# A change to a kernel

A Trainium2 kernel in raw Bass. Each change is traced through the code before it is run; then its result is given, and at the end why.

## The inputs

From the reference program:

~~~python
kernel_name = 'mk_gps_d2_gnn_r16_015d8a'
~~~

The reference program's inputs, by name, type and shape:

~~~text
x: float32 [6250, 256]
src: int32 [100000]
dst: int32 [100000]
edge_weight: float32 [100000]
L0_gnn_W1: float32 [256, 512]
L0_gnn_b1: float32 [512]
L0_gnn_W2: float32 [512, 256]
L0_gnn_b2: float32 [256]
L0_mix_Wq: float32 [256, 256]
L0_mix_Wk: float32 [256, 256]
L0_mix_Wv: float32 [256, 256]
L0_mix_Wm: float32 [256, 256]
L0_mix_W1: float32 [512, 512]
L0_mix_W2: float32 [512, 256]
L0_mix_g1: float32 [256]
L0_mix_b1: float32 [256]
L0_mix_g2: float32 [256]
L0_mix_b2: float32 [256]
L0_ffn_router_w: float32 [32, 256]
L0_ffn_router_b: float32 [32]
L0_ffn_W1: float32 [32, 256, 64]
L0_ffn_b1: float32 [32, 64]
L0_ffn_W2: float32 [32, 64, 256]
L0_ffn_b2: float32 [32, 256]
L1_gnn_weight: float32 [256, 256]
L1_mix_Wq: float32 [4, 256, 256]
L1_mix_Wk: float32 [4, 256, 256]
L1_mix_Wv: float32 [4, 256, 256]
L1_mix_Wo: float32 [4, 256, 256]
L1_mix_bo: float32 [4, 256]
L1_mix_ln1_g: float32 [4, 256]
L1_mix_ln1_b: float32 [4, 256]
L1_mix_W1: float32 [4, 256, 1024]
L1_mix_b1: float32 [4, 1024]
L1_mix_W2: float32 [4, 1024, 256]
L1_mix_b2: float32 [4, 256]
L1_mix_ln2_g: float32 [4, 256]
L1_mix_ln2_b: float32 [4, 256]
L1_ffn_router_w1: float32 [256, 128]
L1_ffn_router_b1: float32 [128]
L1_ffn_router_w2: float32 [128, 6]
L1_ffn_router_b2: float32 [6]
L1_ffn_expert_w1: float32 [6, 256, 256]
L1_ffn_expert_b1: float32 [6, 256]
L1_ffn_expert_w2: float32 [6, 256, 256]
L1_ffn_expert_b2: float32 [6, 256]
L1_ffn_expert_w3: float32 [6, 256, 256]
L1_ffn_expert_b3: float32 [6, 256]
~~~

## The kernel

This version passes the check below. Parts that the changes do not touch are left out, as marked.

~~~python
from contextlib import ExitStack
import concourse.bass as bass
from concourse import mybir
from concourse.alu_op_type import AluOpType as ALU
F32 = mybir.dt.float32
BF16 = mybir.dt.bfloat16
I32 = mybir.dt.int32
U32 = mybir.dt.uint32
ACT = mybir.ActivationFunctionType
AX = mybir.AxisListType
N, D, E = 6250, 256, 100000
T = 125
NT = N // T
CH = 2 * T
NC = N // CH
NP = (NC + 1) // 2
# ... lines 17 to 27 left out
LAYERS = 4
NEXP, HEXP = 32, 64
NEXP1 = 6
EPS = 1e-5
# ... lines 32 to 35 left out
GUESS = 0x5F3759DF
# ... lines 37 to 46 left out
KINDS = {
    "A0": dict(pe=["zT", "k", "v", "q", "ctx"], act=["zT", "v", "kexp", "qexp"],
               dve=ahead(*LN, "z") + ["kmin", "qmin", "k", "q", "ctx"]),
    "B0": dict(pe=["qT", "msg", "mT", "h0", "h1", "out"], act=["qT", "mT", "h0", "h1"],
               dve=LN + ["m"] + ahead("prod", "den", "deneps", "denrec", "q") + ["ox", "or"]
               + ["o" + x for x in LN] + ["oz", "og", "r"]),
    "A1": dict(pe=[], act=[], dve=[]),
    "B1": dict(pe=["zT", "h0", "h1", "h2", "o0", "h3"] + ahead("att") + ["o1", "o2", "out"],
               act=["zT", "h0", "h1", "h2", "h3"],
               dve=ahead("att", "bo", *LN, "z") + ["out", "b2", "nstats", "nmean", "ntake"]),
}
# ... lines 58 to 63 stand in the diff
assert UNITS * NC >= NG and UNITS == 18
def named(now, *names):
    return [(x, now) for x in names]
C0_PE = (named(0, "h0") + named(1, "hT") + named(0, "h1") + named(1, "a0") + named(0, "o0", "h2") + named(1, "a1")
         + named(0, "o1", "h3") + named(1, "g") + named(0, "o2", "h4", "o3", "h5") + named(1, "zT")
         + named(0, "o4", "h6") + named(1, "logit") + named(0, "o5", "h7") + named(1, "oneT") + named(0, "o6", "out"))
# ... lines 70 to 87 left out
A1_PE = (named(0, "k.0", "k.1") + named(-1, "qT.0", "qT.1") + named(0, "q.0", "q.1", "kT.0", "kT.1")
         + named(1, "zT.0", "zT.1") + named(0, "ctx"))
A1_ACT = (named(0, "drop", "kexp.0", "kexp.1") + named(-1, "qT.0", "qT.1") + named(0, "kT.0", "kT.1")
          + named(1, "zT.0", "zT.1") + named(0, "qexp.0", "qexp.1"))
A1_DVE = (named(0, "kmax.0", "kmax.1", "runmax", "negmax", "drop") + named(1, "z.0", "z.1")
          + named(0, "qmax.0", "qmax.1", "keep", "qsub.0", "qsub.1", "qsum.0", "qsum.1", "qrec.0", "qrec.1",
                  "q.0", "q.1", "ctx"))
def slots_of(j):
    return () if not 0 <= j < NP else (0, 1) if 4 * j + 2 < NT else (0,)
def len_of(j):
    return len(slots_of(j))
class Steps:
    def __init__(self, sem, names, total=NC, base=0):
        self.sem, self.count, self.made = sem, {}, base
        n = base
        for j in range(-2, total + 1):
            for name, later in names:
                if 0 <= j + later < total and not (name[-2:] == ".1" and len(slots_of(j + later)) == 1):
# ... lines 106 to 108 left out
    def done(self, name, j):
        return self.sem, self.count[name, j]
    def add(self, name, j):
        self.made += 1
        assert self.count[name, j] == self.made, (name, j)
        return self.sem, 1
    def end(self):
        return self.sem, self.last
TURNS = {f"B1.{n}": 4 for n in range(1, LAYERS)}
TURNS_FROM = {"B1.1": NP - 2}
# ... lines 119 to 122 left out
LAST_TURNS = TURNS[f"B1.{LAYERS - 1}"] - (_turns - NS // RING)
assert 0 <= LAST_TURNS <= TURNS[f"B1.{LAYERS - 1}"]
GROUPS = RING // 2
def turns(phase, i):
    if phase not in TURNS:
        return 0, 0
    if phase in TURNS_FROM and (not isinstance(i, int) or i < TURNS_FROM[phase]):
        return 0, 0
    if isinstance(i, int) and i == NP - 1 and phase == f"B1.{LAYERS - 1}":
# ... lines 132 to 138 left out
        self.phase, self.next, self.begun = None, 0, 0
        at = 0
        for phase in PHASES:
# ... lines 142 to 147 left out
    def done(self, phase, stage, i, s=1):
        names, early = self.names[phase], self.ahead[phase]
        if stage in early:
            if first(i):
                return self.sem, self.base[phase] + 2 * early.index(stage) + s + 1
            i = i - 1
        at = self.base[phase] + 2 * len(early) + 2 * names.index(stage) + s + 1
        return self.sem, i * (2 * len(names)) + at
    def add(self, phase, stage, slots, s=None):
        names, early = self.names[phase], self.ahead[phase]
        n = 2 if s is None else 3 - len(slots)
        if self.phase != phase:
            self.phase, self.next, self.begun = phase, 0, 0
        if self.begun < 2 * len(early):
            assert early[self.begun // 2] == stage, stage
            self.begun += n
            return self.sem, n
        skipped = 0
        if stage not in early and len(slots) == 1:
            while names[self.next // 2] in early:
                self.next += 2
                skipped += 2
        assert names[self.next // 2] == stage and (self.next % 2 if s else not self.next % 2), stage
        self.next += n
        if stage not in early and len(slots) == 1 and set(names[self.next // 2:]) <= set(early):
            skipped += 2 * len(names) - self.next
            self.next = 2 * len(names)
        self.next %= 2 * len(names)
        return self.sem, n + skipped
# ... lines 177 to 181 left out
    def done(self, phase, i, s):
        before = self.phases.index(phase) * (NP - s)
        return self.sems[s], 16 * i + 16 * (before + 1)
# ... lines 185 to 192 left out
def pairs_next(engine, begin, body):
    begin(0, (0, 1))
# ... lines 195 to 219 left out
def build(nc, a, out):
    ctx = ExitStack()
    with ctx:
        def sb(name, shape, dt=F32):
            return ctx.enter_context(nc.sbuf_tensor("sb_" + name, shape, dt))
        def sem(name):
            return ctx.enter_context(nc.semaphore(name))
# ... lines 227 to 237 left out
        SUM = [x[0:T, :].rearrange("p (t n) -> p t n", n=D + 1) for x in (state_all, free_all)]
        XM = SUM[0][:, :, 0:D]
        MVA = sb("MVA", [T, NT, 2])
# ... lines 241 to 255 left out
        blocks = sb("blocks", [128, 128])
# ... lines 257 to 274 left out
        DG, DY, DT = (sb(n, [T, NT]) for n in ("DG", "DY", "DT"))
# ... lines 276 to 282 left out
        col_at, at = {}, 0
# ... lines 284 to 306 left out
        bank = [ctx.enter_context(nc.psum_tensor(f"bank{n}", [128, 512], F32)) for n in range(8)]
# ... lines 308 to 330 left out
        ZA = [x.rearrange("p (s t n) -> p s t n", s=2, t=2) for x in
# ... lines 332 to 396 left out
        pe_done = Stages(sem("psum_filled"), "pe")
# ... lines 398 to 431 left out
        a1_pe, a1_act, a1_dve = [], [], []
        for made_so_far, name, names in ((a1_pe, "pe", A1_PE), (a1_act, "act", A1_ACT), (a1_dve, "dve", A1_DVE)):
            a1_sem = sem("a1_" + name)
            for n in range(LAYERS):
                made_so_far.append(Steps(a1_sem, names, NP, made_so_far[-1].last if n else 0))
        norm_step = sem("norm_step")
# ... lines 438 to 441 left out
        weights_loaded = {p: sem("weights_" + p.replace(".", "_")) for p in PHASES}
        weights_loaded["C0a"], weights_loaded["C0b"] = sem("weights_C0a"), sem("weights_C0b")
        for n in ("gnn1", "exp_up", "exp_rest"):
            weights_loaded[n] = sem("weights_" + n)
        weight_loads = {}
# ... lines 447 to 469 left out
        def wait(engine, mark):
            engine.wait_ge(*mark)
        def hold(engine):
            engine.nop(nofuse=True)
        def enter(engine, phase):
            for stages in (pe_done, act_done, dve_done):
                if phase != "A0":
                    wait(engine, stages.all(phase))
            for t in ALL_TRANSFERS:
                for mark in t.all(phase):
                    if mark[1]:
                        wait(engine, mark)
            if kind(phase) == "B1":
                for of_layers in (a1_pe, a1_act, a1_dve):
                    wait(engine, of_layers[int(phase[3:])].end())
            if phase == "A1.0":
                for steps_done in (c0_pe, c0_act, c0_dve):
                    wait(engine, steps_done.end())
                for sems in (x2_stored, xn1_stored):
                    for j in (NC - 2, NC - 1):
                        wait(engine, moved(sems, j))
# ... lines 491 to 499 left out
        def enter_c0(engine):
            for stages in (pe_done, act_done, dve_done):
                wait(engine, stages.all("A1.0"))
# ... lines 503 to 543 left out
        def _(sp):
            def load(phase, *moves):
                for dst, source in moves:
                    sp.dma_start(dst, source).then_inc(weights_loaded[phase], 16)
# ... lines 548 to 594 left out
            def load_b0(i, slots):
                for s in slots:
                    if not first(i):
                        wait(sp, pe_done.done("B0", "qT", i - 1, s))
                    sp.dma_start(QT[s], tiles(q0_d)[:, bass.ds(4 * i + 2 * s, 2), :])\
                        .then_inc(q_loaded.sems[s], 16)
                for s in slots:
                    if not first(i):
                        wait(sp, pe_done.done("B0", "h1", i - 1, s))
# ... lines 604 to 660 left out
            for n in range(LAYERS):
# ... lines 662 to 670 left out
                def load_for_next(n=n):
                    wait(sp, context(f"A1.{n}", "cleared"))
# ... lines 673 to 677 left out
                def load_b1(i, slots, phase=f"B1.{n}"):
                    for s in slots:
                        if not first(i):
                            wait(sp, pe_done.done(phase, "att", i - 1, s))
# ... lines 682 to 699 left out
            for j in range(NP):
# ... lines 701 to 703 left out
                for n in range(2 * j, min(2 * j + 2, 2 * NEXP1)):
                    dst, source = expert(1 + n // NEXP1, n % NEXP1)
                    sp.dma_start(dst, source).then_inc(weights_loaded["exp_rest"], 16)
# ... lines 707 to 731 left out
            for j in range(NC):
                sp.wait_ge(gate_added, 5 * (j + 1))
                sp.dma_start(tiles(out)[:, 2 * j:2 * j + 2, :], XM[:, 2 * j:2 * j + 2, :]).then_inc(out_stored, 16)
            sp.wait_ge(out_stored, 16 * NC)
        @block.gpsimd
        def _(pool):
# ... lines 738 to 765 left out
            made(nc.gpsimd.memset(blocks[:], 0.0))
            made(nc.gpsimd.memset(CTX[:], 0.0))
            pool.wait_ge(consts_made, 15)
            for h in range(4):
                made(nc.gpsimd.memset(blocks[32 * h:32 * h + 32, 32 * h:32 * h + 32], 1.0))
# ... lines 771 to 799 left out
            wait(pool, pe_done.all("A1.0"))
            wait(pool, dve_done.all("A1.0"))
# ... lines 802 to 856 left out
        def _(act):
# ... lines 858 to 864 left out
            def body_a0(i, slots):
                for s in slots:
                    wait(act, pe_done.done("A0", "zT", i, s))
# ... lines 868 to 870 left out
                for s in slots:
                    wait(act, pe_done.done("A0", "v", i, s))
# ... lines 873 to 894 left out
            enter(act, "B0")
            def body_b0(i, slots):
                for s in slots:
                    wait(act, pe_done.done("B0", "qT", i, s))
                    move(QF[s], pfeat(PC[s])).then_inc(*act_done.add("B0", "qT", slots, s))
                for s in slots:
                    wait(act, pe_done.done("B0", "mT", i, s))
# ... lines 902 to 905 left out
                for h, P in enumerate((PB, PC)):
                    for s in slots:
                        wait(act, pe_done.done("B0", f"h{h}", i, s))
# ... lines 909 to 946 left out
            for n in range(LAYERS):
                def body_a1(j, n=n, phase=f"A1.{n}"):
                    if 0 <= j < NP:
                        wait(act, a1_dve[n].done("drop", j))
                        move(AL[:], AL[:], ACT.Exp, scale=SCALE).then_inc(*a1_act[n].add("drop", j))
                    for s in slots_of(j):
                        for k in range(2):
                            ins = move(PF[s][:, k, :], pfeat(PB[s])[:, k, :], ACT.Exp,
                                       bias=NEG[:, k:k + 1], scale=SCALE)
                        ins.then_inc(*a1_act[n].add(f"kexp.{s}", j))
                    for s in slots_of(j - 1):
                        wait(act, a1_pe[n].done(f"qT.{s}", j - 1))
                        if j >= 2:
                            wait(act, q_stored.done(phase, j - 2, s))
                        move(QF[s], pfeat(PC[s])).then_inc(*a1_act[n].add(f"qT.{s}", j - 1))
                    for s in slots_of(j):
                        wait(act, a1_pe[n].done(f"kT.{s}", j))
                        move(KT[s], ptok(PB[s])).then_inc(*a1_act[n].add(f"kT.{s}", j))
                    for s in slots_of(j + 1):
                        wait(act, a1_pe[n].done(f"zT.{s}", j + 1))
                        for k in range(2):
                            ins = move(FT[s][:, k, :], pfeat(PSUMS[s])[:, k, :], ACT.Identity,
                                       bias=col("ln1_b", 2 * n + k), scale=col("ln1_g", 2 * n + k))
                        ins.then_inc(*a1_act[n].add(f"zT.{s}", j + 1))
# ... lines 971 to 978 stand in the diff
                def body_b1(i, slots, phase=f"B1.{n}", n=n):
                    for s in slots:
                        wait(act, pe_done.done(phase, "zT", i, s))
                        for k in range(2):
                            ins = move(FT[s][:, k, :], pfeat(PB[s])[:, k, :], ACT.Identity,
                                       bias=col("ln2_b", 2 * n + k), scale=col("ln2_g", 2 * n + k))
                        ins.then_inc(*act_done.add(phase, "zT", slots, s))
                    for p in range(4):
                        for s in slots:
                            wait(act, pe_done.done(phase, f"h{p}", i, s))
                            for b in range(2):
                                ins = move(HT[:, s, 2 * p + b, :], pfeat((PB, PC)[p % 2][s])[:, b, :], ACT.Gelu,
                                           bias=col("up_b", 8 * n + 2 * p + b))
                            ins.then_inc(*act_done.add(phase, f"h{p}", slots, s))
                pairs(act, body_b1)
            enter_c1(act)
            def body_c1(j):
                if j + 2 < NP:
                    wait(act, c1_pe.done("hT", j + 2))
                    for s in (slots_of(j + 2)):
# ... lines 999 to 1006 left out
                if 0 <= j + 1 < NP:
                    wait(act, c1_pe.done("zT", j + 1))
                    for s in (slots_of(j + 1)):
# ... lines 1010 to 1012 left out
                    for s in (slots_of(j + 1)):
# ... lines 1014 to 1041 left out
        def _(dve):
            def self_wait(phase, stage, i, s=1):
                wait(dve, dve_done.done(phase, stage, i, s))
            def rsqrt(v, y, t, half_bits, mark):
                mark(1, nc.vector.tensor_scalar(y.bitcast(I32), v.bitcast(I32), 1, None, ALU.arith_shift_right))
                mark(2, nc.vector.tensor_scalar(v, v, -0.5, None, ALU.mult))
                mark(3, nc.vector.tensor_scalar(y.bitcast(I32), y.bitcast(I32), -1, half_bits, ALU.mult, ALU.add))
                for n in range(3):
                    mark(4 + 3 * n, nc.vector.tensor_tensor(t, y, y, ALU.mult))
                    mark(5 + 3 * n, nc.vector.tensor_tensor(t, t, v, ALU.mult))
                    mark(6 + 3 * n, nc.vector.scalar_tensor_tensor(y, t, 1.5, y, ALU.add, ALU.mult))
            def norm(phase, i, slots, source, pre="", ready=None):
# ... lines 1054 to 1056 left out
                for s in slots:
                    if ready:
                        ready(s)
# ... lines 1060 to 1072 left out
                def mark(k, ins):
                    ins.then_inc(*dve_done.add(phase, pre + RSQRT[k], slots))
                    self_wait(phase, pre + RSQRT[k], i)
                mark(0, nc.vector.tensor_scalar(v, MV[:, 0:n, :, 1], EPS, None, ALU.add))
                rsqrt(v, y, t, GUESS, mark)
            def normed(s, dst, x, t):
                return nc.vector.tensor_scalar(dst[:, t, :], x[:, t, :], MV[:, s, t, 0:1], RY[:, s, t:t + 1],
                                               ALU.subtract, ALU.mult)
            def state(i, s):
                return XM[:, bass.ds(4 * i + 2 * s, 2), :]
# ... lines 1083 to 1103 left out
            def blocks_of_keys(step, key):
                step(nc.vector.tensor_copy(keyf, key))
                step(nc.vector.tensor_scalar(blk, keyf, float((T - 1) / 2), 1.0 / T, ALU.subtract, ALU.mult))
                step(nc.vector.tensor_scalar(blk, blk, ROUND, ROUND, ALU.add, ALU.subtract))
            def halves_of_blocks(step):
                step(nc.vector.tensor_scalar(half, blk, 0.5, 0.5, ALU.subtract, ALU.mult))
                step(nc.vector.tensor_scalar(half, half, ROUND, ROUND, ALU.add, ALU.subtract))
# ... lines 1111 to 1142 left out
            def decode_counts(step):
# ... lines 1144 to 1146 left out
                step(nc.vector.tensor_scalar(second_of, both_of, *HIGH, ALU.subtract, ALU.mult))
                step(nc.vector.tensor_scalar(second_of, second_of, ROUND, ROUND, ALU.add, ALU.subtract))
                step(nc.vector.scalar_tensor_tensor(first_of, second_of, -SECOND, both_of, ALU.mult, ALU.add))
            def slots_placed(step, e, columns):
                at, slot = (x[:, columns] for x in (start, lane))
                step(nc.vector.tensor_scalar(slot, at, 63.5, 1.0 / 128, ALU.subtract, ALU.mult))
                step(nc.vector.tensor_scalar(slot, slot, ROUND, ROUND, ALU.add, ALU.subtract))
# ... lines 1154 to 1156 left out
            def sort_first_strips():
# ... lines 1158 to 1161 left out
                for n in range(STRIPS):
                    columns = slice(STRIP * n, STRIP * (n + 1))
# ... lines 1164 to 1175 left out
            def sort_first_rest():
                columns = slice(FIRST_COLUMNS, EC)
# ... lines 1178 to 1181 left out
                def after(*marks):
                    dve.wait_ge(sort_step, max([FIRST_REST] + [done[x] for x in marks if x in done]))
                def mark(ins, *of):
                    ins.then_inc(sort_step, 1)
                    done[of] = FIRST_REST + len(done) + 1
                for b in range(NT + 2):
                    if b < NT:
                        after(("copy", b - 4))
                        mark(nc.vector.tensor_scalar(masks[b % 4], blk[:, columns], iota_b[:, b:b + 1], None, ALU.is_equal),
                             "is", b)
                    if 0 <= b - 1 < NT:
                        after(("is", b - 1), ("copy", b - 3))
# ... lines 1194 to 1196 left out
                    if 0 <= b - 2:
                        after(("scan", b - 2), ("copy", b - 3))
# ... lines 1199 to 1213 left out
            def sort_decode(e):
# ... lines 1215 to 1217 left out
                step(nc.vector.tensor_scalar(is_b, rank, *HIGH, ALU.subtract, ALU.mult))
                step(nc.vector.tensor_scalar(is_b, is_b, ROUND, ROUND, ALU.add, ALU.subtract))
                step(nc.vector.scalar_tensor_tensor(rank, is_b, -SECOND, rank, ALU.mult, ALU.add))
                step(nc.vector.tensor_tensor(is_b, is_b, rank, ALU.subtract))
# ... lines 1222 to 1286 left out
            def begin_a0(i, slots):
                norm("A0", i, slots, lambda s: XC[s], ready=lambda s: wait(dve, x_loaded.done("A0", i, s)))
                for s in slots:
                    if not first(i):
                        wait(dve, pe_done.done("A0", "zT", i - 1, s))
# ... lines 1292 to 1294 left out
            def body_a0(i, slots, after):
# ... lines 1296 to 1298 left out
                for s in slots:
                    wait(dve, pe_done.done("A0", "k", i, s))
                    nc.vector.tensor_scalar(KT[s], ptok(PB[s]), 0.0, None, ALU.min)\
                        .then_inc(*dve_done.add("A0", "kmin", slots, s))
                for s in slots:
                    wait(dve, pe_done.done("A0", "q", i, s))
# ... lines 1305 to 1313 left out
                for s in slots:
                    wait(dve, pe_done.done("A0", "ctx", i, s))
                    if s == 1:
                        self_wait("A0", "ctx", i, 0)
                    elif not first(i):
                        self_wait("A0", "ctx", i - 1, 1)
                    nc.vector.tensor_tensor(CTX[:], CTX[:], PB[s][:, :].rearrange("p (k n) -> p k n", k=2)[:, :, 0:129],
                                            ALU.add).then_inc(*dve_done.add("A0", "ctx", slots, s))
                rank_beside(i, 1)
            pairs_next(dve, begin_a0, body_a0)
            self_wait("A0", "ctx", NP - 1)
            def make_context(phase):
# ... lines 1326 to 1342 left out
                wait(dve, context(phase, "ready"))
# ... lines 1344 to 1349 left out
            enter(dve, "B0")
            dve.wait_ge(weights_loaded["B0"], weight_loads["B0"])
            nc.vector.tensor_tensor(rowB[:], rowB[:], rowC, ALU.add).then_inc(degree_step, 1)
            dve.wait_ge(degree_step, 1)
            def begin_b0(i, slots):
                for s in slots:
                    wait(dve, q_loaded.done("B0", i, s))
                    if not first(i):
                        wait(dve, pe_done.done("B0", "mT", i - 1, s))
# ... lines 1359 to 1375 left out
            def body_b0(i, slots, after):
                norm("B0", i, slots, lambda s: ptok(PB[s]), ready=lambda s: wait(dve, pe_done.done("B0", "msg", i, s)))
# ... lines 1378 to 1380 left out
                if after:
                    begin_b0(i + 1, after)
# ... lines 1383 to 1395 left out
                norm("B0", i, slots, lambda s: ptok(PA[s]), "o",
                     ready=lambda s: wait(dve, pe_done.done("B0", "out", i, s)))
# ... lines 1398 to 1438 left out
            def add_sums(phase, i, slots):
                for s in slots:
                    wait(dve, z_loaded.done(phase, i, s))
                    if not first(i):
                        wait(dve, pe_done.done(phase, "hT", i - 1, s))
                    nc.vector.tensor_tensor(KT[s], ZT[s], SUM[1][:, bass.ds(4 * i + 2 * s, 2), 0:D], ALU.add)\
                        .then_inc(*dve_done.add(phase, "h", slots, s))
            def take_records(e):
# ... lines 1447 to 1453 left out
                step(nc.vector.tensor_scalar(row_of[:], word, 62.0, 1.0 / 128, ALU.subtract, ALU.mult))
                step(nc.vector.tensor_scalar(row_of[:], row_of[:], ROUND, ROUND, ALU.add, ALU.subtract))
# ... lines 1456 to 1470 left out
            def of_block(b):
                return XM[:, bass.ds(b, 1), :].rearrange("p u n -> p (u n)")
# ... lines 1473 to 1483 left out
            def scale_c0(pre, j):
                s = j % 2
                def mark(k, ins):
                    ins.then_inc(*c0_dve.add(pre + RSQRT[k], j))
                    wait(dve, c0_dve.done(pre + RSQRT[k], j))
                mark(0, nc.vector.tensor_scalar(RV[:, s, :], MV[:, s, :, 1], EPS, None, ALU.add))
                rsqrt(RV[:, s, :], RY[:, s, :], RT[:, s, :], GUESS, mark)
            def normed_c0(s, t, dst, x):
                return nc.vector.tensor_scalar(dst, x, MV[:, s, t, 0:1], RY[:, s, t:t + 1], ALU.subtract, ALU.mult)
            def body_c0(j):
# ... lines 1494 to 1530 left out
                if ends:
# ... lines 1532 to 1541 left out
                    for t in range(2):
                        ins = nc.vector.tensor_copy(MVA[:, bass.ds(was[t], 1), :], MV[:, s, t:t + 1, :])
# ... lines 1544 to 1589 left out
                    nc.vector.tensor_scalar(OHM[:, s, :], PC[0][0:NEXP, 0:CH], -1.0, None, ALU.add)\
                        .then_inc(*c0_dve.add("mask", c))
                units(8)
            take_records(0)
            for g in range(LEAD):
                make_one_hots(g)
# ... lines 1596 to 1601 stand in the diff
                        wait(dve, a1_dve[n].done(stage, i))
                    slots = slots_of(j)
                    for s in slots:
                        wait(dve, a1_pe[n].done(f"k.{s}", j))
                        nc.vector.tensor_reduce(KM[:, s, :], pfeat(PB[s]), AX.X, ALU.max)\
                            .then_inc(*a1_dve[n].add(f"kmax.{s}", j))
                    if slots:
                        after(f"kmax.{slots[-1]}")
# ... lines 1610 to 1613 left out
                        ins.then_inc(*a1_dve[n].add("runmax", j))
                        after("runmax")
                        if j:
                            wait(dve, a1_act[n].done("kexp.1", j - 1))
                            after("ctx", j - 1)
                        nc.vector.tensor_scalar(NEG[:], NM[:], -SCALE, None, ALU.mult)\
# ... lines 1620 to 1633 stand in the diff
                            .then_inc(*a1_dve[n].add(f"qmax.{s}", j))
                    if slots:
                        after("drop")
                        nc.vector.tensor_copy(RUN[:], NM[:]).then_inc(*a1_dve[n].add("keep", j))
                    for s in slots:
                        after(f"qmax.{s}")
                        if j:
                            wait(dve, a1_pe[n].done(f"qT.{s}", j - 1))
                        nc.vector.tensor_tensor(heads(QT[s]), heads(ptok(PA[s])), per_head(s), ALU.subtract)\
                            .then_inc(*a1_dve[n].add(f"qsub.{s}", j))
                    for s in slots:
                        wait(dve, a1_act[n].done(f"qexp.{s}", j))
                        nc.vector.tensor_reduce(DN[:, s, :], heads(QT[s]), AX.X, ALU.add)\
                            .then_inc(*a1_dve[n].add(f"qsum.{s}", j))
                    for s in slots:
                        after(f"qsum.{s}")
                        nc.vector.reciprocal(DN[:, s, :], DN[:, s, :]).then_inc(*a1_dve[n].add(f"qrec.{s}", j))
                    for s in slots:
                        after(f"qrec.{s}")
                        nc.vector.tensor_tensor(heads(QT[s]), heads(QT[s]), per_head(s), ALU.mult)\
                            .then_inc(*a1_dve[n].add(f"q.{s}", j))
                    if slots:
                        wait(dve, a1_pe[n].done("ctx", j))
                        wait(dve, a1_act[n].done("drop", j))
                        if j:
                            after("ctx", j - 1)
                        for k in range(2):
                            if j:
                                ins = nc.vector.scalar_tensor_tensor(CTXA[:, k, :], CTXA[:, k, :], AL[:, k:k + 1],
                                                                     PC[k][:, 0:D + 1], ALU.mult, ALU.add)
# ... lines 1664 to 1683 stand in the diff
                enter(dve, f"B1.{n}")
                dve.wait_ge(weights_loaded[f"B1.{n}"], weight_loads[f"B1.{n}"])
                def begin_b1(i, slots, phase=f"B1.{n}"):
                    for s in slots:
                        wait(dve, pe_done.done(phase, "att", i, s))
                        nc.vector.tensor_tensor(state(i, s), state(i, s), ptok(PB[s]), ALU.add)\
# ... lines 1690 to 1693 left out
                            .then_inc(*dve_done.add(phase, "bo", slots, s))
                    norm(phase, i, slots, lambda s: state(i, s),
                         ready=lambda s: (self_wait(phase, "bo", i, s), hold(dve)))
                    for s in slots:
                        if not first(i):
                            wait(dve, pe_done.done(phase, "zT", i - 1, s))
# ... lines 1700 to 1706 stand in the diff
                        one_hots_beside(phase, i, 0)
                    add_groups_beside(phase, i, 0, 0, 4)
                    one_hots_beside(phase, i, 1)
                    add_groups_beside(phase, i, 1, 0, 4)
                    one_hots_beside(phase, i, 2)
                    add_groups_beside(phase, i, 2, 0, 4)
                    one_hots_beside(phase, i, 3)
                    add_groups_beside(phase, i, 3, 0, 2)
# ... lines 1715 to 1720 stand in the diff
                            .then_inc(*dve_done.add(phase, "out", slots, s))
                    for s in slots:
                        self_wait(phase, "out", i, s)
                        nc.vector.tensor_tensor(state(i, s), state(i, s), both(rowB[:]), ALU.add)\
                            .then_inc(*dve_done.add(phase, "b2", slots, s))
                    if phase == f"B1.{LAYERS - 1}":
# ... lines 1727 to 1745 left out
                    for s in slots:
                        self_wait(phase, "nmean", i, s)
                        nc.vector.tensor_copy(MVA[:, bass.ds(4 * i + 2 * s, 2), :], MV[:, s, :, :])\
                            .then_inc(*dve_done.add(phase, "ntake", slots, s))
                pairs_next(dve, begin_b1, body_b1)
            enter_c1(dve)
            count = [1]
            def mark(k, ins):
                ins.then_inc(degree_step, 1)
                count[0] += 1
                dve.wait_ge(degree_step, count[0])
            degrees = SUM[1][:, :, D:D + 1].rearrange("p t u -> p (t u)")
            mark(0, nc.vector.tensor_scalar(DG[:], degrees, 1.0, None, ALU.max))
            rsqrt(DG[:], DY[:], DT[:], GUESS, mark)
# ... lines 1760 to 1777 left out
            def body_c1(j):
# ... lines 1779 to 1784 left out
                if 0 <= j + 1 < NP:
                    wait(dve, c1_pe.done("gnn", j + 1))
                    for t in range(r):
                        ins = nc.vector.scalar_tensor_tensor(XM[:, ch + t, :], ptok(PB[t // 2])[:, t % 2, :],
                                                             DY[:, ch + t:ch + t + 1], XM[:, ch + t, :],
# ... lines 1790 to 1792 left out
                    for t in range(r):
                        ins = nc.vector.bn_stats(STAT4[:, t, :], XM[:, ch + t, :])
# ... lines 1795 to 1799 left out
                if j >= 0:
# ... lines 1801 to 1805 left out
                    made("lsub", nc.vector.tensor_tensor(lg, lg, wide(LM4[:, 0:n], NEXP1), ALU.subtract))
                if 0 <= j + 1 < NP:
                    def norm_mark(k, ins):
                        made(RSQRT[k], ins, j + 1)
                    norm_mark(0, nc.vector.tensor_scalar(RV4[:, 0:r], MV4[:, 0:r, 1], EPS, None, ALU.add))
                    rsqrt(RV4[:, 0:r], RY4[:, 0:r], RT4[:, 0:r], GUESS, norm_mark)
                if j >= 0:
# ... lines 1813 to 1829 left out
                    made("gdif", nc.vector.tensor_tensor(GD4[:, 0:n], MX4[:, 0:n, 1], MX4[:, 0:n, 0], ALU.subtract))
                if 0 <= j + 1 < NP:
                    if j + 1 >= ZN:
                        wait(dve, (z_scattered[(j + 1) % ZN], 64 * sum(len_of(i) for i in range((j + 1) % ZN, j + 1, ZN))))
                    for t in range(r):
                        ins = nc.vector.tensor_scalar(ZR[(j + 1) % ZN][t // 2][:, t % 2, :], XM[:, ch + t, :],
                                                      MV4[:, t, 0:1], RY4[:, t:t + 1], ALU.subtract, ALU.mult)
# ... lines 1837 to 1843 left out
                    made("at", nc.vector.tensor_tensor(
                        AT[:, 0:n], PSUMS[1][0:T, 0:8 * n].rearrange("p (t e) -> p t e", t=n),
                        CAPS.rearrange("p (u e) -> p u e", u=1).to_broadcast([T, n, 8]), ALU.add))
# ... lines 1847 to 1851 left out
                    made("add", nc.vector.tensor_reduce(ADD, PAIR[:, 0:n].rearrange("p t e -> p e t"), AX.X, ALU.add))
# ... lines 1853 to 1867 left out
            step("whole", nc.vector.tensor_scalar(tilesT, tilesT, ROUND, ROUND, ALU.add, ALU.subtract))
# ... lines 1869 to 1875 left out
            step("done", nc.vector.tensor_scalar(ended, iota_t[0:NEXP1, 0:NX], endedT[0:NEXP1, :], None, ALU.is_ge))
# ... lines 1877 to 1880 left out
            step("rel", nc.vector.tensor_tensor(tile_in, tile_in, START, ALU.subtract))
# ... lines 1882 to 1885 left out
            def place_results():
# ... lines 1887 to 1891 left out
                place(nc.vector.scalar_tensor_tensor(shift, PSUMS[1][0:T, 192:192 + NEXP1], float(TILE),
                                                     CAPS[:, 0:NEXP1], ALU.mult, ALU.subtract))
# ... lines 1894 to 1901 left out
            for name in ("exp_up", "exp_rest"):
                dve.wait_ge(weights_loaded[name], weight_loads[name])
# ... lines 1904 to 1943 left out
            for j in range(NC):
                dve.wait_ge(bias_made, j + 1)
                nc.vector.tensor_tensor(XM[:, 2 * j:2 * j + 2, :], XM[:, 2 * j:2 * j + 2, :], ptok(BIASED[j % 4]), ALU.add)\
# ... lines 1947 to 1949 left out
                for k in range(2):
                    for t in range(2):
                        if k:
                            dve.wait_ge(gate_added, 5 * j + 2 + t)
                        x = XM[:, 2 * j + t, :]
# ... lines 1955 to 1957 left out
        def _(pe):
# ... lines 1959 to 1964 left out
            def tokens(dst, source, w, k0=0, k1=2, begin=True, end=True):
                for k in range(k0, k1):
                    for t in range(2):
                        ins = nc.tensor.matmul(dst[:, t, :], source[:, k, T * t:T * t + T], w[:, k, :],
                                               start=(begin and k == k0 and t == 0), stop=(end and k == k1 - 1),
# ... lines 1970 to 2018 left out
            def begin(phase):
                if phase != "A0":
                    enter(pe, phase)
                pe.wait_ge(weights_loaded[phase], weight_loads[phase])
# ... lines 2023 to 2031 left out
            begin("A0")
            pe.wait_ge(consts_turned, 3)
            def body_a0(i, slots):
                for s in slots:
# ... lines 2036 to 2038 left out
                    turn_tok(pfeat(PA[s]), ZT[s]).then_inc(*pe_done.add("A0", "zT", slots, s))
                for s in slots:
                    wait(pe, act_done.done("A0", "zT", i, s))
                    if not first(i):
                        wait(pe, dve_done.done("A0", "ctx", i - 1, s))
                    tokens(ptok(PB[s]), FT[s], wk).then_inc(*pe_done.add("A0", "k", slots, s))
                for s in slots:
                    if not first(i):
                        wait(pe, act_done.done("A0", "v", i - 1, s))
                    tokens(ptok(PC[s]), FT[s], wv).then_inc(*pe_done.add("A0", "v", slots, s))
                for s in slots:
                    tokens(ptok(PA[s]), FT[s], wq).then_inc(*pe_done.add("A0", "q", slots, s))
                for s in slots:
                    wait(pe, dve_done.done("A0", "k", i, s))
                    wait(pe, act_done.done("A0", "v", i, s))
                    add_context(PB[s], s).then_inc(*pe_done.add("A0", "ctx", slots, s))
# ... lines 2055 to 2061 left out
            def make_context(phase, w):
# ... lines 2063 to 2072 left out
                else:
                    wait(pe, context(phase, "normed"))
                    wait(pe, a1_act[int(phase[3:])].end())
                    wait(pe, a1_dve[int(phase[3:])].end())
# ... lines 2077 to 2092 left out
            pe.wait_ge(weights_loaded["B0"], weight_loads["B0"])
            make_context("A0", w0_m)
            sort_counts(1)
            begin("B0")
            wait(pe, context("A0", "cleared"))
            def body_b0(i, slots):
                for s in slots:
# ... lines 2100 to 2102 left out
                    turn_tok(pfeat(PC[s]), QT[s]).then_inc(*pe_done.add("B0", "qT", slots, s))
                for s in slots:
                    wait(pe, act_done.done("B0", "qT", i, s))
                    tokens(ptok(PB[s]), QF[s], MM).then_inc(*pe_done.add("B0", "msg", slots, s))
                for s in slots:
# ... lines 2108 to 2110 left out
                    turn_tok(pfeat(PA[s]), TM[s]).then_inc(*pe_done.add("B0", "mT", slots, s))
                for h, P in enumerate((PB, PC)):
                    for s in slots:
# ... lines 2114 to 2116 left out
                        hidden(pfeat(P[s]), w0_mix1, 2 * h, ((FT[s], 0), (QF[s], 2)))\
                            .then_inc(*pe_done.add("B0", f"h{h}", slots, s))
                for s in slots:
                    wait(pe, act_done.done("B0", "h1", i, s))
                    tokens(ptok(PA[s]), HT[:, s], w0_mix2, 0, 4).then_inc(*pe_done.add("B0", "out", slots, s))
# ... lines 2122 to 2124 left out
            pe.wait_ge(weights_loaded["C0a"], weight_loads["C0a"])
            def body_c0(j):
# ... lines 2127 to 2202 left out
                if j == 0:
                    pe.wait_ge(consts_made, 22)
                    pe.wait_ge(weights_loaded["C0b"], weight_loads["C0b"])
# ... lines 2206 to 2246 left out
            for j in range(-2, NC):
                body_c0(j)
            for n in range(LAYERS):
                def body_a1(j, n=n):
                    for s in slots_of(j):
                        wait(pe, a1_act[n].done(f"zT.{s}", j))
# ... lines 2253 to 2258 stand in the diff
                        turn_tok(pfeat(PC[s]), QT[s]).then_inc(*a1_pe[n].add(f"qT.{s}", j - 1))
                    for s in slots_of(j):
                        if j:
                            wait(pe, a1_dve[n].done(f"qsub.{s}", j - 1))
                        tokens(ptok(PA[s]), FT[s], wq).then_inc(*a1_pe[n].add(f"q.{s}", j))
                    for s in slots_of(j):
                        wait(pe, a1_act[n].done(f"kexp.{s}", j))
                        for t in range(2):
                            for k in range(2):
                                ins = nc.tensor.transpose(ptok(PB[s])[:, t, 128 * k:128 * k + 128],
                                                          PF[s][:, k, T * t:T * t + T], ident[:])
                        ins.then_inc(*a1_pe[n].add(f"kT.{s}", j))
                    for s in slots_of(j + 1):
                        wait(pe, a1_dve[n].done(f"z.{s}", j + 1))
                        if j >= 0:
                            wait(pe, a1_act[n].done(f"zT.{s}", j))
                        turn_tok(pfeat(PSUMS[s]), ZA[(j + 1) % 2][:, s, :, :]).then_inc(*a1_pe[n].add(f"zT.{s}", j + 1))
                    slots = slots_of(j)
                    if slots:
                        wait(pe, a1_act[n].done(f"kT.{slots[-1]}", j))
                        for s in slots_of(j - 1):
                            wait(pe, a1_act[n].done(f"qT.{s}", j - 1))
                        for k in range(2):
                            for s in slots:
                                for t in range(2):
                                    ins = nc.tensor.matmul(PC[k][:, 0:D + 1], KT[s][:, t, 128 * k:128 * k + 128],
# ... lines 2285 to 2292 stand in the diff
                wait(pe, context(f"A1.{n}", "cleared"))
                def begin_b1(i, slots, phase=f"B1.{n}"):
                    for s in slots:
                        wait(pe, q_loaded.done(phase, i, s))
                        if not first(i):
                            wait(pe, act_done.done(phase, "h2", i - 1, s))
                        tokens(ptok(PB[s]), QF[s], MM).then_inc(*pe_done.add(phase, "att", slots, s))
                def body_b1(i, slots, after, phase=f"B1.{n}", begin_next=begin_b1):
                    for s in slots:
                        wait(pe, dve_done.done(phase, "z", i, s))
                        turn_tok(pfeat(PB[s]), ZT[s]).then_inc(*pe_done.add(phase, "zT", slots, s))
                    def up(p):
                        for s in slots:
                            if p == 0:
                                wait(pe, act_done.done(phase, "zT", i, s))
                            elif p == 1 and not first(i):
                                wait(pe, act_done.done(phase, "h3", i - 1, s))
                            elif p >= 2:
                                wait(pe, act_done.done(phase, f"h{p - 2}", i, s))
                            hidden(pfeat((PB, PC)[p % 2][s]), w1_up, 2 * p, ((FT[s], 0),))\
                                .then_inc(*pe_done.add(phase, f"h{p}", slots, s))
                    def down(p, stage):
                        for s in slots:
                            wait(pe, act_done.done(phase, f"h{p}", i, s))
                            if p == 0 and not first(i):
                                wait(pe, dve_done.done(phase, "out", i - 1, s))
                            tokens(ptok(PA[s]), HT[:, s], w1_down, 2 * p, 2 * p + 2, p == 0, p == 3)\
                                .then_inc(*pe_done.add(phase, stage, slots, s))
                    sum_groups_beside(phase, i, 0, 0, 2)
                    up(0)
                    sum_groups_beside(phase, i, 0, 2, 4)
                    up(1)
                    sum_groups_beside(phase, i, 1, 0, 2)
                    up(2)
                    sum_groups_beside(phase, i, 1, 2, 4)
                    down(0, "o0")
                    sum_groups_beside(phase, i, 2, 0, 2)
                    up(3)
                    sum_groups_beside(phase, i, 2, 2, 4)
                    if after:
                        begin_next(i + 1, after)
                    sum_groups_beside(phase, i, 3, 0, 2)
                    down(1, "o1")
                    down(2, "o2")
                    sum_groups_beside(phase, i, 3, 2, 4)
                    down(3, "out")
                pairs_next(pe, begin_b1, body_b1)
            enter_c1(pe)
            pe.wait_ge(weights_loaded["gnn1"], weight_loads["gnn1"])
            pe.wait_ge(routing_cleared, 2)
            def body_c1(j):
                if j + 2 < NP:
                    for s in (slots_of(j + 2)):
# ... lines 2346 to 2357 left out
                    for s in (slots_of(j + 2)):
# ... lines 2359 to 2370 left out
                if 0 <= j + 1 < NP:
                    wait(pe, c1_dve.done("z", j + 1))
                    for s in (slots_of(j + 1)):
# ... lines 2374 to 2376 left out
                    for s in (slots_of(j + 1)):
# ... lines 2378 to 2382 left out
                    for s in (slots_of(j + 1)):
# ... lines 2384 to 2403 left out
            for name in ("exp_up", "exp_rest"):
                pe.wait_ge(weights_loaded[name], weight_loads[name])
# ... lines 2406 to 2490 left out
~~~

## The check

Each version is built for the chip and then run in the instruction-level simulator with its race detector on. The run must end, and the outputs must be finite and agree with the reference within bounds. A version can fail by a data race, a semaphore race, a deadlock, NaN or inf, wrong values, a read of memory that it has not written, or a refusal by the build. The simulator fills memory that was never written with NaN and refuses most reads of bytes that still belong to an earlier tile. The race detector takes semaphore waits and drains, with what follows from them, as order. Queue order serves between TensorE's matmuls and transposes, except in the row-tile case below; on another engine it does not order a compute instruction's write after an earlier compute instruction's read, whatever the distance. It also counts as data races, when nothing orders them, two engines on one PSUM bank and 32-partition quadrant, reads included; two matmuls from different row tiles of one tiling mode into one bank and quadrant; and two Pool instructions in which different Q7 cores both read or both write the same 16 partitions, the cores being counted from each operand's start partition. A wait on an engine's compute instruction covers its earlier compute instructions. Most reads of SBUF or PSUM bytes last written under another tensor's name are refused, padding included.

## Change 1, to the kernel above

~~~diff
--- before.py
+++ after.py
@@ -58,6 +58,7 @@
 KINDS[f"B1.{LAYERS - 1}"] = KINDS["B1"] | dict(dve=ahead("att", "bo", *LN, "z") + ["out", "b2", "xa"])
 PHASES = ["A0", "B0"] + [x for n in range(LAYERS) for x in (f"A1.{n}", f"B1.{n}")]
 LEAD = 4
+NORM_STEPS = 28
 PACED = 0
 FLYING = 4
 UNITS = 2 * ((NG + 2 * NC - 1) // (2 * NC))
@@ -971,8 +972,12 @@
                     for s in slots_of(j):
                         wait(act, a1_dve[n].done(f"qsub.{s}", j))
                         move(QT[s], QT[s], ACT.Exp, scale=SCALE).then_inc(*a1_act[n].add(f"qexp.{s}", j))
-                enter(act, f"A1.{n}")
-                for j in range(-1, NP + 1):
+                if not n:
+                    enter(act, f"A1.{n}")
+                body_a1(-1)
+                if n:
+                    enter(act, f"A1.{n}")
+                for j in range(NP + 1):
                     body_a1(j)
                 make_context(f"A1.{n}")
                 enter(act, f"B1.{n}")
@@ -1596,6 +1601,28 @@
             for j in range(-2, NC + 1):
                 body_c0(j)
             enter(dve, "A1.0")
+            def norms_of(n, first_block, blocks, ready=lambda: None):
+                norm_marks = [NORM_STEPS * n + (0 if first_block == 0 else 15)]
+                at = slice(first_block, first_block + blocks)
+                def mark(k, ins):
+                    ins.then_inc(norm_step, 1)
+                    norm_marks[0] += 1
+                    dve.wait_ge(norm_step, norm_marks[0])
+                if first_block == 0:
+                    for x in ZA:
+                        mark(0, nc.vector.memset(x[:, :, :, D:D + 1], 1.0))
+                ready()
+                mark(0, nc.vector.tensor_scalar(DG[:, at], MVA[:, at, 1], EPS, None, ALU.add))
+                rsqrt(DG[:, at], DY[:, at], DT[:, at], GUESS, mark)
+            def normed_a1(j, n):
+                for s in slots_of(j + 1):
+                    if j >= 1:
+                        wait(dve, a1_pe[n].done("ctx", j - 1))
+                    for t in range(2):
+                        b = 4 * (j + 1) + 2 * s + t
+                        ins = nc.vector.tensor_scalar(ZA[(j + 1) % 2][:, s, t, 0:D], XM[:, b, :], MVA[:, b, 0:1],
+                                                      DY[:, b:b + 1], ALU.subtract, ALU.mult)
+                    ins.then_inc(*a1_dve[n].add(f"z.{s}", j + 1))
             for n in range(LAYERS):
                 def body_a1(j, n=n):
                     def after(stage, i=j):
@@ -1620,14 +1647,7 @@
                             .then_inc(*a1_dve[n].add("negmax", j))
                         nc.vector.tensor_tensor(AL[:], RUN[:], NM[:], ALU.subtract)\
                             .then_inc(*a1_dve[n].add("drop", j))
-                    for s in slots_of(j + 1):
-                        if j >= 1:
-                            wait(dve, a1_pe[n].done("ctx", j - 1))
-                        for t in range(2):
-                            b = 4 * (j + 1) + 2 * s + t
-                            ins = nc.vector.tensor_scalar(ZA[(j + 1) % 2][:, s, t, 0:D], XM[:, b, :], MVA[:, b, 0:1],
-                                                          DY[:, b:b + 1], ALU.subtract, ALU.mult)
-                        ins.then_inc(*a1_dve[n].add(f"z.{s}", j + 1))
+                    normed_a1(j, n)
                     for s in slots:
                         wait(dve, a1_pe[n].done(f"q.{s}", j))
                         nc.vector.tensor_reduce(DN[:, s, :], heads(ptok(PA[s])), AX.X, ALU.max)\
@@ -1664,20 +1684,13 @@
                             else:
                                 ins = nc.vector.tensor_copy(CTXA[:, k, :], PC[k][:, 0:D + 1])
                         ins.then_inc(*a1_dve[n].add("ctx", j))
-                def norms_of_all(n=n):
-                    made_so_far = [15 * n]
-                    def mark(k, ins):
-                        ins.then_inc(norm_step, 1)
-                        made_so_far[0] += 1
-                        dve.wait_ge(norm_step, made_so_far[0])
-                    for x in ZA:
-                        mark(0, nc.vector.memset(x[:, :, :, D:D + 1], 1.0))
-                    mark(0, nc.vector.tensor_scalar(DG[:], MVA[:, :, 1], EPS, None, ALU.add))
-                    rsqrt(DG[:], DY[:], DT[:], GUESS, mark)
                 if n:
                     enter(dve, f"A1.{n}")
-                norms_of_all()
-                for j in range(-1, NP + 1):
+                    norms_of(n, 4 * (NP - 1), 2)
+                else:
+                    norms_of(n, 0, NT)
+                    body_a1(-1)
+                for j in range(NP + 1):
                     body_a1(j)
                 wait(dve, a1_dve[n].end())
                 make_context(f"A1.{n}")
@@ -1700,7 +1713,7 @@
                         normed(s, ZT[s], state(i, s), 0)
                         normed(s, ZT[s], state(i, s), 1).then_inc(*dve_done.add(phase, "z", slots, s))
                     one_hots_beside(phase, i, 0)
-                def body_b1(i, slots, after, phase=f"B1.{n}", begin=begin_b1):
+                def body_b1(i, slots, after, phase=f"B1.{n}", begin=begin_b1, n=n):
                     if phase in TURNS_FROM and isinstance(i, int) and i == TURNS_FROM[phase]:
                         dve.wait_ge(sums_zeroed, 1)
                         take_records(1)
@@ -1715,6 +1728,10 @@
                     if after:
                         begin(i + 1, after)
                     add_groups_beside(phase, i, 3, 2, 4)
+                    if not after and slots == (0,) and phase != f"B1.{LAYERS - 1}":
+                        norms_of(n + 1, 0, 4 * (NP - 1),
+                                 lambda: (self_wait(phase, "ntake", i - 1), wait(dve, pe_done.done(phase, "out", i - 1))))
+                        normed_a1(-1, n + 1)
                     for s in slots:
                         wait(dve, pe_done.done(phase, "out", i, s))
                         nc.vector.tensor_tensor(state(i, s), state(i, s), ptok(PA[s]), ALU.add)\
@@ -2253,6 +2270,8 @@
                         if j:
                             wait(pe, a1_act[n].done(f"kT.{s}", j - 1))
                         hidden(pfeat(PB[s]), wk, 0, ((FT[s], 0),)).then_inc(*a1_pe[n].add(f"k.{s}", j))
+                    if j == 0 and n:
+                        enter(pe, f"A1.{n}")
                     for s in slots_of(j - 1):
                         wait(pe, a1_dve[n].done(f"q.{s}", j - 1))
                         wait(pe, a1_dve[n].done("ctx", j - 1))
@@ -2285,8 +2304,11 @@
                                                            ZA[j % 2][:, s, t, 0:D + 1], start=(s == 0 and t == 0),
                                                            stop=(s == slots[-1] and t == 1))
                         ins.then_inc(*a1_pe[n].add("ctx", j))
-                begin(f"A1.{n}")
-                for j in range(-1, NP + 1):
+                if not n:
+                    enter(pe, f"A1.{n}")
+                body_a1(-1)
+                pe.wait_ge(weights_loaded[f"A1.{n}"], weight_loads[f"A1.{n}"])
+                for j in range(NP + 1):
                     body_a1(j)
                 make_context(f"A1.{n}", wo)
                 begin(f"B1.{n}")
~~~

### Trace

1. The diff, hunk by hunk.
 - `NORM_STEPS = 28`: a constant used for the base of the `norm_step` waits.
 - ACT: for n = 0 `enter` still precedes `body_a1(-1)`. For n > 0 `enter(act, "A1.n")` moves behind it. This touches FT, PSUMS and `a1_act`.
 - DVE: new `norms_of(n, first_block, blocks, ready)` and `normed_a1(j, n)`. They touch ZA, DG, DY, DT, MVA, XM, `norm_step` and `a1_dve`.
 - DVE `body_a1`: the z block is replaced by `normed_a1(j, n)`.
 - DVE layer loop: `norms_of_all` goes. Layer 0 calls `norms_of(0, 0, NT)` and `body_a1(-1)`. Later layers call `norms_of(n, 4 * (NP - 1), 2)` and start at j = 0.
 - DVE `body_b1`: receives n. On its last trip, in every layer but the last, it runs `norms_of(n + 1, 0, 48, ready)` and `normed_a1(-1, n + 1)`.
 - PE: `enter` moves into `body_a1(0)` for n > 0, after the k matmuls, and the weight wait moves behind `body_a1(-1)`.

2. Sizes. NT = 6250 / 125 = 50, NC = 25, NP = 13. `slots_of(12)` tests 4 * 12 + 2 = 50 < 50, which is false, so it gives (0,). Pair 12 holds blocks 48 and 49. 4 * (NP - 1) = 48, so the early part covers blocks 0..47 and the late part blocks 48..49. The split covers all 50 blocks once.

3. Step orders of A1. Does the builder's assertion in `Steps.add` still hold? On DVE, `body_a1(-1)` has `slots_of(-1)` = (), so the printed lines add only z.0 and z.1 of pair 0. `normed_a1(-1, n + 1)` adds the same two, on `a1_dve[n + 1]`. That list is built with base `made_so_far[-1].last`, and at that moment `a1_dve[n]` is complete, because A1.n finished before B1.n. The order that `A1_DVE` gives, z of pair j + 1 between `drop` and `qmax`, is unchanged. No assertion is upset by the printed lines.

4. ACT and PE in layer 0. ACT does `enter`, then -1, then 0..13, as before. PE formerly waited for weights before `body_a1(-1)`. That body only turns ZA[0] into PSUMS by `turn_tok` and reads no layer weight, and `k` in `body_a1(0)` follows the weight wait. Layer 0 keeps its order on these engines.

5. DVE in layer 0: what does `norm_step` reach? `norms_of(0, 0, 50)` starts with `norm_marks = [28 * 0 + 0]` = 0.
 - `for x in ZA: mark(0, ...memset...)`: ZA has two members, indexed by `% 2`, which gives 1 and 2.
 - `mark(0, ...tensor_scalar(DG...))`: 3.
 - `rsqrt`: marks 1, 2, 3 and then three rounds of three, so 12 marks: 4..15.
 Each mark increments by 1 and waits for the same number. All waits are met and the semaphore stands at 15. This agrees with the old base `15 * n`, which fitted 15 marks per layer.

6. Does anything else run for n = 0? In the layer loop, `norms_of(n, 4 * (NP - 1), 2)` stands under `if n:`, so layer 0 has no second part. A second part makes 1 + 12 = 13 marks, and 15 + 13 = 28 is the source of `NORM_STEPS`. So 28 is the count of a layer that runs both parts, whereas layer 0 runs only the 15 of one whole pass.

7. The next use is at the end of B1.0. On i = 12, `after` is empty, `slots == (0,)`, and `phase` "B1.0" is not "B1.3", so `norms_of(1, 0, 48, ...)` runs. Its base is `NORM_STEPS * n + 0` = 28 * 1 = 28. The first memset's mark increments `norm_step` from 15 to 16, sets `norm_marks[0]` to 29, and then does `dve.wait_ge(norm_step, 29)`. The value is 16.

8. Question: can 13 more increments arrive from elsewhere? In the printed code the only increment of `norm_step` is `ins.then_inc(norm_step, 1)` in `mark` of `norms_of`, issued by DVE itself, and DVE is the engine that waits. Some lines are left out. Yet the passing code's waits at `15 * n + k` each served to order one DVE instruction after the previous one. Thirteen foreign increments would have let those waits pass before their instruction was done, which the race detector would have met. So the earlier code leaves no room for foreign increments, and the wait at 29 has no producer.

9. Could the call be skipped? The guard needs one slot and no following pair. `pairs_next` is left out past its first line, but it must process pair 12 with `slots_of(12)` = (0,) and nothing after it, because blocks 50 and 51 do not exist. If the guard never fired, pair 0's z would never be made for layer 1, since DVE starts there at j = 0. Then `norms_of(1, 48, 2)` would have base 28 + 15 = 43 and wait for 44 at 16. That path stops as well.

10. What the stop does to the others. DVE holds before `ready()` and before `add(phase, "out")` of pair 12. ACT and PE, entering layer 1, need `zT` after `a1_dve[1].done("z.0", 0)`, which never comes. SP's and Pool's later work waits on DVE too. Nothing breaks the wait.

11. The remaining places, briefly.
 - The `ready` lambda waits `ntake` of pair 11 and PE `out` of pair 11. `ntake` covers the MVA writes of blocks 44..47, and waiting on it covers DVE's earlier ones. It stands after the memsets, before the MVA read.
 - `normed_a1(-1, 1)` reads XM blocks 0..3 and writes ZA[0] while B1.0 may still be running on PE. The buffers under ZA are set in left-out lines, so whether the memset of column D overlaps an access by another engine cannot be settled here. Such an overlap would have to occur at the two memsets, of which only the first is issued.
 - PE's `turn_tok` into PSUMS before `enter` in layer 1 depends on z.0, so it cannot be reached.
 - Operands: memset, `tensor_scalar` on `DG[:, at]` and `bitcast` of column slices are the same SBUF fp32 forms as before, so no refusal is seen.

12. Weighing. The `norm_step` shortfall is certain on every schedule: 16 reached, 29 demanded, the waiter being the only producer. It is met at the end of layer 0's B1, before any result of the early layer 1 work. A conflict of the one issued ZA memset with a B1 reader is possible but rests on unseen lines. The forecast is a hang on DVE at the first mark of `norms_of(1, 0, 48)`.

Verdict before the run: it deadlocks (chance of passing: 3 in 100).

### Result

The version deadlocked.

~~~text
DeadlockException: Deadlock detected!
simulate(): machine quiescent with 26 timeline(s) still parked — deadlock:
  core 0 I-16318: parked on SemWait { wait: SyncWait { sync_type: semaphore, id: 206, ant_name: Some("srec_taken"), wait_mode: sem_ge_imm, wait_value: Some(8), wait_reg: None }, receive_overhead_ns: 8 }
  core 0 I-22078: parked on SemWait { wait: SyncWait { sync_type: semaphore, id: 158, ant_name: Some("a1_pe"), wait_mode: sem_ge_imm, wait_value: Some(139), wait_reg: None }, receive_overhead_ns: 8 }
  core 0 I-3418: parked on SemWait { wait: SyncWait { sync_type: semaphore, id: 102, ant_name: Some("dve_stage_done"), wait_mode: sem_ge_imm, wait_value: Some(2288), wait_reg: None }, receive_overhead_ns: 0 }
  core 0 I-41760: parked on SemWait { wait: SyncWait { sync_type: semaphore, id: 161, ant_name: Some("norm_step"), wait_mode: sem_ge_imm, wait_value: Some(29), wait_reg: None }, receive_overhead_ns: 7 }
  core 0 I-60284: parked on SemWait { wait: SyncWait { sync_type: semaphore, id: 160, ant_name: Some("a1_dve"), wait_mode: sem_ge_imm, wait_value: Some(241), wait_reg: None }, receive_overhead_ns: 29 }
[cut]
~~~

## Trying a fix

Steps 5 to 8 found it: I-41760 is parked on `norm_step` for 29, the first mark of `norms_of(1, 0, 48)`, with 16 reached. Layer 0 makes 15 marks, so `NORM_STEPS * n` is 13 too high for every later layer. The base needs that subtraction.

~~~diff
--- before.py
+++ after.py
@@ -1603,5 +1603,5 @@
             enter(dve, "A1.0")
             def norms_of(n, first_block, blocks, ready=lambda: None):
-                norm_marks = [NORM_STEPS * n + (0 if first_block == 0 else 15)]
+                norm_marks = [max(0, NORM_STEPS * n - 13) + (0 if first_block == 0 else 15)]
                 at = slice(first_block, first_block + blocks)
                 def mark(k, ins):
~~~

Layer 0 ends at 15. Layer 1 starts at 28 - 13 = 15, reaches 30, then 43; layer 2 starts at 43 and layer 3 at 71. Every wait then equals its own increment. The remaining risk is the early layer 1 work that the hang hid: the storage under ZA stands in left-out lines and might still be in use during B1. The waits on earlier PE and DVE work make a second fault less likely than a pass. Chance of passing: 82 in 100.

The patched version passed the check.

The run confirms the new base: layer 0 ends at 15, and layers 1, 2 and 3 start at 15, 43 and 71. It also met no conflict over the early ZA memsets in the simulated schedule; the patched version was not run on a chip. The patch cures the fault, adds no wait and gives up no part of the change. Its literal 13 is `NORM_STEPS` less 15, and has to follow if either count changes.

## Why change 1 failed

The deciding rule comes from the code: a base must equal the increments already made. Before the change, `15 * n` matched the 15 marks of every layer, which kept each wait on its own increment. A chip would hang too; the Trainium skill's page on debugging hangs names unsatisfiable semaphore waits as a cause. The chip case was not run.

The trace in hindsight. The forecast of the trace was right, and steps 5 to 7 decided it. Step 8 excluded foreign increments by inference over left-out lines; the parked `norm_step` wait settles that none sufficed. Step 9 relied on the left-out rest of `pairs_next`; the same wait shows that the guard fired. Step 10 is borne out by the parked waits on `a1_pe` and `a1_dve`. Step 11 left open whether the early ZA memsets meet another reader. The patched version keeps those memsets and the early call, and passed, so the race detector met no conflict there.

To carry over. When a per-layer block of semaphore marks is split or partly moved to the previous layer, count the marks of the first layer separately and compare each base with the increments actually made before it.
